# A change to a kernel

A Trainium2 kernel in Tile for eight cores. Each change is traced through the code before it is run; then its result is given, and at the end why.

## The inputs

The reference program's inputs, by name, type and shape, before any split over the cores:

~~~text
x: bfloat16 [128, 128, 256]
adj: bfloat16 [128, 128, 128]
L0_gnn_w_se: bfloat16 [3, 256]
L0_gnn_b_se: bfloat16 [3]
L0_gnn_conv1_w: bfloat16 [256, 256, 1]
L0_gnn_bn1_g: bfloat16 [256]
L0_gnn_bn1_b: bfloat16 [256]
L0_gnn_bn1_m: bfloat16 [256]
L0_gnn_bn1_v: bfloat16 [256]
L0_gnn_conv2_w: bfloat16 [256, 256, 17]
L0_gnn_bn2_g: bfloat16 [256]
L0_gnn_bn2_b: bfloat16 [256]
L0_gnn_bn2_m: bfloat16 [256]
L0_gnn_bn2_v: bfloat16 [256]
L0_gnn_w_msg: bfloat16 [256, 256]
L0_gnn_b_msg: bfloat16 [256]
L0_gnn_w_ih: bfloat16 [768, 512]
L0_gnn_b_ih: bfloat16 [768]
L0_gnn_w_hh: bfloat16 [768, 256]
L0_gnn_b_hh: bfloat16 [768]
L1_gnn_W1: bfloat16 [5, 256, 512]
L1_gnn_b1: bfloat16 [5, 512]
L1_gnn_W2: bfloat16 [5, 512, 256]
L1_gnn_b2: bfloat16 [5, 256]
L1_gnn_fusion_w: bfloat16 [5]
~~~

## The kernel

This version passes the check below. Parts that the changes do not touch are left out, as marked.

~~~python
import numpy as np
import ml_dtypes
import concourse.bass as bass
import concourse.tile as tile
from concourse import mybir
from concourse.replica_groups import get_cc_xor_peer_info
BF = mybir.dt.bfloat16
F32 = mybir.dt.float32
ALU = mybir.AluOpType
ACT = mybir.ActivationFunctionType
AX = mybir.AxisListType
RG = [list(range(8))]
EPS = 1e-5
GROUPS = [list(range(25)), list(range(9)), [0, 9, 10, 11, 12, 13, 14],
          [6, 7, 8, 12, 13, 14], [3, 4, 5, 9, 10, 11]]
GN = [25, 9, 7, 6, 6]
GOFF = [0, 100, 136, 164, 188, 212]
NC_ = 212
def input_shard_spec():
    ax = ("core_a", "core_b", "hbm")
    return {"x": (ax, None, None), "adj": (ax, None, None)}
def _tables():
# ... lines 23 to 36 left out
    t["eye32"] = np.tile(np.eye(32), (4, 1))
# ... lines 38 to 42 left out
    gid = np.array([g for g in range(1, 5) for _ in range(4 * GN[g])])
    g1[:112] = (gid[:, None] == gid[None, :])
    for g in range(1, 5):
        g1[111 + g] = gid == g
# ... lines 47 to 62 left out
def kernel(tc, ins, outs):
    nc = tc.nc
    x, adj, out = ins["x"], ins["adj"], outs[0]
    MM, TR = nc.tensor.matmul, nc.tensor.transpose
    tab_np, toff = _tables()
# ... lines 68 to 70 left out
    with st:
        P = st.enter_context(tc.sbuf_pool(name="persist", bufs=1))
        C_cm = tc.sbuf_pool(name="conv", bufs=1)
        pp = tp = st.enter_context(tc.psum_pool(name="pp", bufs=8))
        tab = P.tile([128, tab_np.shape[1]], BF, name="tab")
        nc.sync.dma_start(out=tab[:, 0:128], in_=tab_d[:, 0:128])
        def T(k):
            o, w = toff[k]
            return tab[:, o:o + w]
        ident = T("ident")
        C = st.enter_context(C_cm)
        C2 = st.enter_context(tc.sbuf_pool(name="conv2", bufs=1))
        CW = st.enter_context(tc.sbuf_pool(name="cwork", bufs=2))
        nat_cm = tc.sbuf_pool(name="nat", bufs=1)
        N = nat_cm.__enter__()
        xt = P.tile([128, 4, 4, 256], BF, name="xt")
        xr = x.rearrange("(j g) (c n) d -> j n (g c) d", g=4, n=32)
        for gh in range(2):
            for j in range(4):
                eng = nc.sync if j % 2 == 0 else nc.scalar
                eng.dma_start(out=xt[32 * j:32 * j + 32, 2 * gh:2 * gh + 2].rearrange("p g c d -> p (g c) d"),
                              in_=xr[j, :, 8 * gh:8 * gh + 8])
        c1_n = C2.tile([128, 2, 256], BF, name="c1_n", offset=25600)
        nc.scalar.dma_start(out=c1_n[:], in_=ins["L0_gnn_conv1_w"].rearrange("(a p) i k -> p a (i k)", p=128))
        c2_n = C2.tile([128, 2, 256, 17], BF, name="c2_n", offset=0)
        nc.scalar.dma_start(out=c2_n[:, 0], in_=ins["L0_gnn_conv2_w"][0:128])
        vecA = P.tile([14, 128], BF, name="vecA")
        vecB = P.tile([40, 128], BF, name="vecB")
        vro = {}
        r = 0
        for nm, w_, pat in (("L0_gnn_bn1_g", 2, "(a p) -> a p"), ("L0_gnn_bn1_b", 2, "(a p) -> a p"),
                            ("L0_gnn_bn1_m", 2, "(a p) -> a p"), ("L0_gnn_bn1_v", 2, "(a p) -> a p"),
                            ("L0_gnn_w_se", 6, "s (k p) -> (s k) p"),
# ... lines 104 to 107 left out
            vro[nm] = r
            src = ins[nm].rearrange(pat, p=128)
            if r < 14:
                nc.gpsimd.dma_start(out=vecA[r:r + w_, :], in_=src)
            else:
                nc.sync.dma_start(out=vecB[r - 14:r - 14 + w_, :], in_=src)
            r += w_
        adjP = P.tile([128, 4, 32], BF, name="adjP")
        ar = adj.rearrange("(j g) n m -> j n g m", g=4)
        for j in range(4):
            nc.sync.dma_start(out=adjP[32 * j:32 * j + 32], in_=ar[j, 0:32, :, 0:32])
        nc.sync.dma_start(out=tab[:, 128:], in_=tab_d[:, 128:])
        nc.sync.dma_start(out=c2_n[:, 1], in_=ins["L0_gnn_conv2_w"][128:256])
        wmsg_n = C2.tile([128, 2, 256], BF, name="wmsg_n", offset=26624)
        nc.sync.dma_start(out=wmsg_n[:], in_=ins["L0_gnn_w_msg"].rearrange("(a p) i -> p a i", p=128))
        msgb = N.tile([128, 256], BF, name="msgb")
        nc.sync.dma_start(out=msgb[:], in_=ins["L0_gnn_b_msg"].rearrange("(o d) -> o d", o=1).broadcast_to([128, 256]))
        bse = P.tile([128, 3], BF, name="bse")
        nc.sync.dma_start(out=bse[:], in_=ins["L0_gnn_b_se"].rearrange("(o d) -> o d", o=1).broadcast_to([128, 3]))
        adj_n = N.tile([128, 8, 2, 128], BF, name="adj_n")
        nc.sync.dma_start(out=adj_n[:], in_=adj.rearrange("b n m -> (b n m)").rearrange("(q p r m) -> p q r m", p=128, r=2, m=128))
        whh_n = N.tile([128, 6, 256], BF, name="whh_n")
        nc.sync.dma_start(out=whh_n[:], in_=ins["L0_gnn_w_hh"].rearrange("(a p) i -> p a i", p=128))
        wih_n = N.tile([128, 6, 512], BF, name="wih_n")
        nc.sync.dma_start(out=wih_n[:], in_=ins["L0_gnn_w_ih"].rearrange("(a p) i -> p a i", p=128))
        w1 = P.tile([128, 5, 2, 512], BF, name="w1")
        w2 = P.tile([128, 5, 4, 256], BF, name="w2")
        fw = P.tile([128, 5], BF, name="fw")
        nc.sync.dma_start(out=fw[:], in_=ins["L1_gnn_fusion_w"].rearrange("(o d) -> o d", o=1).broadcast_to([128, 5]))
        P1 = P.tile([128, 4, NC_], BF, name="P1")
        P2a = P.tile([128, 4, 100], BF, name="P2a")
        P2b = P.tile([128, 4, 112], BF, name="P2b")
        SA = P.tile([128, 4, 256], BF, name="SA")
        SB = P.tile([128, 4, 256], BF, name="SB")
        o_ones, o_g1 = toff["ones"][0], toff["g1"][0]
        b2d = ins["L1_gnn_b2"]
        nc.sync.dma_start(out=P2a[100:101], in_=tab_d[0:1, o_ones:o_ones + 100].unsqueeze(1).broadcast_to([1, 4, 100]))
        nc.sync.dma_start(out=P2b[112:116], in_=tab_d[112:116, o_g1:o_g1 + 112].unsqueeze(1).broadcast_to([4, 4, 112]))
        nc.sync.dma_start(out=SA[100:101], in_=b2d[0:1, :].unsqueeze(1).broadcast_to([1, 4, 256]))
        nc.sync.dma_start(out=SB[112:116], in_=b2d[1:5, :].unsqueeze(1).broadcast_to([4, 4, 256]))
        mhalf = P.tile([128, 20], F32, name="mhalf")
        nc.gpsimd.memset(mhalf[:], -0.5)
        def rsqrt_eps(dst, var, n, shape_tmp):
            t = P.tile([128, n], F32, name=shape_tmp)
            nc.vector.tensor_scalar(out=t[:], in0=var, scalar1=EPS, scalar2=None, op0=ALU.add)
            return nc.gpsimd.tensor_tensor(out=dst, in0=t[:], in1=mhalf[:, 0:n], op=ALU.pow)
        c1p = C.tile([128, 2, 16, 4, 36], BF, name="c1p")
        nc.vector.memset(c1p[:, :, :, :, 0:2], 0.0)
        nc.vector.memset(c1p[:, :, :, :, 34:36], 0.0)
        AL = N.tile([128, 16, 32], BF, name="AL")
        AR = N.tile([128, 16, 32], BF, name="AR")
# ... lines 159 to 162 left out
        flip = [0]
        def evac(dst, src):
            flip[0] ^= 1
            if flip[0]:
                nc.vector.tensor_copy(dst, src)
            else:
                nc.scalar.copy(dst, src)
        def wtrans_unit(nat, na, w, k0, kk, ev=evac):
            ps = pp.tile([128, kk, na * 128], BF, name="wps", tag="pp")
            for k in range(kk):
                for a in range(na):
                    TR(ps[:, k, 128 * a:128 * a + 128], nat[:, a, 128 * (k0 + k):128 * (k0 + k) + 128], ident)
            ev(w[:, k0:k0 + kk, :], ps[:])
        hT = P.tile([128, 2, 16, 128], BF, name="hT")
        st6 = P.tile([128, 16, 6], F32, name="st6")
        mv = P.tile([128, 16, 2], F32, name="mv")
        rstd = P.tile([128, 16], F32, name="rstd")
        nmr = P.tile([128, 16], F32, name="nmr")
        xn = C2.tile([128, 4, 4, 256], BF, name="xn", offset=17408)
        hTv = hT[:].rearrange("p k (h j e) (c n) -> p k h e j c n", h=2, e=2, n=32)
        c1T = P.tile([128, 2, 256], BF, name="c1T")
        wmT = P.tile([128, 2, 256], BF, name="wmT")
        vT = P.tile([128, 54], F32, name="vT")
        bni = P.tile([128, 4], F32, name="bni")
        bsc = P.tile([128, 4], F32, name="bsc")
        bbi = P.tile([128, 4], F32, name="bbi")
        brz = P.tile([128, 4], F32, name="brz")
        wse = P.tile([128, 3, 2], BF, name="wse")
# ... lines 191 to 194 left out
        c2T = C.tile([128, 2, 17, 256], BF, name="c2T")
        ET = mybir.EngineType
        rts = [P.tile([128, 4], F32, name=f"rt{g}") for g in range(4)]
        def ln_stats(g):
            gs = slice(4 * g, 4 * g + 4)
            for c in range(4):
                nc.vector.bn_stats(out=st6[:, 4 * g + c, :], in_=xt[:, g, c, :])
            for c in range(4):
                nc.vector.bn_aggr(out=mv[:, 4 * g + c, :], in_=st6[:, 4 * g + c, :])
            nc.vector.tensor_scalar(out=rts[g][:], in0=mv[:, gs, 1], scalar1=EPS, scalar2=None, op0=ALU.add)
            nc.gpsimd.tensor_tensor(out=rstd[:, gs], in0=rts[g][:], in1=mhalf[:, 0:4], op=ALU.pow)
            if g < 3:
                nc.vector.tensor_scalar(out=nmr[:, gs], in0=mv[:, gs, 0], scalar1=-1.0, scalar2=None, op0=ALU.mult)
                nc.gpsimd.tensor_tensor(out=nmr[:, gs], in0=nmr[:, gs], in1=rstd[:, gs], op=ALU.mult)
        def ln_apply(g):
            for c in range(4):
                i = 4 * g + c
                if g < 3:
                    nc.scalar.activation(out=xn[:, g, c, :], in_=xt[:, g, c, :], func=ACT.Relu, bias=nmr[:, i:i + 1],
                                         scale=rstd[:, i:i + 1])
                else:
                    nc.vector.tensor_scalar(out=xn[:, g, c, :], in0=xt[:, g, c, :], scalar1=mv[:, i, 0:1],
                                            scalar2=rstd[:, i:i + 1], op0=ALU.subtract, op1=ALU.mult)
        def ln_trans(g):
            ps = pp.tile([128, 2, 4, 128], BF, name="tps", tag="pp")
            for c in range(4):
                for k in range(2):
                    TR(ps[:, k, c, :], xn[:, g, c, 128 * k:128 * k + 128], ident)
            return ps
        def ln_evac(g, ps):
            for k in range(2):
                nc.vector.tensor_scalar(out=hTv[:, k, g // 2, g % 2], in0=ps[:, k].rearrange("p c (j n) -> p j c n", n=32),
                                        scalar1=0.0, scalar2=None, op0=ALU.max)
        def bn_pow(i):
            v = vro[("L0_gnn_bn1_v", "L0_gnn_bn2_v")[i]]
            rsqrt_eps(bni[:, 2 * i:2 * i + 2], vT[:, v:v + 2], 2, f"bnt{i}")
        def bn_consts(i):
            q = ("L0_gnn_bn1_", "L0_gnn_bn2_")[i]
            sl = slice(2 * i, 2 * i + 2)
            vv = lambda nm: vT[:, vro[q + nm]:vro[q + nm] + 2]
            nc.vector.tensor_mul(bsc[:, sl], bni[:, sl], vv("g"))
            nc.vector.tensor_mul(bbi[:, sl], bsc[:, sl], vv("m"))
            nc.vector.tensor_sub(bbi[:, sl], vv("b"), bbi[:, sl])
        def conv1_unit(m, h, jp):
            b0 = 8 * h + 4 * jp
            ps = pp.tile([128, 4, 128], F32, name="c1ps", tag="pp")
            for k in range(2):
                MM(ps[:], c1T[:, k, 128 * m:128 * m + 128], hT[:, k, b0:b0 + 4, :], start=k == 0, stop=k == 1)
            return nc.scalar.activation(out=c1p[:, m, b0:b0 + 4, :, 2:34].rearrange("p b f s -> p b s f"),
                                        in_=ps[:].rearrange("p b (s f) -> p b s f", f=4), func=ACT.Relu,
                                        bias=bbi[:, m:m + 1], scale=bsc[:, m:m + 1])
        c2u = [(k, t0) for k in range(2) for t0 in range(0, 17, 4)]
        def c2_unit(eng):
            k, t0 = c2u.pop(0)
            tn = min(4, 17 - t0)
            ps = pp.tile([128, tn, 256], BF, name="c2ps", tag="pp")
            for t in range(tn):
                for a in range(2):
                    TR(ps[:, t, 128 * a:128 * a + 128], c2_n[:, a, 128 * k:128 * k + 128, t0 + t], ident)
            if eng is nc.scalar:
                nc.scalar.copy(c2T[:, k, t0:t0 + tn, :], ps[:])
            else:
                nc.vector.tensor_copy(c2T[:, k, t0:t0 + tn, :], ps[:])
        with tc.manual_schedule(engines={ET.PE, ET.Pool, ET.DVE, ET.Activation}):
            ln_stats(0)
            wtrans_unit(c1_n, 2, c1T, 0, 2, nc.scalar.copy)
            ps = pp.tile([128, 64], BF, name="vps", tag="pp")
            TR(ps[:, 0:14], vecA[:], ident[0:14, 0:14])
            ln_stats(1)
            nc.vector.tensor_copy(vT[:, 0:14], ps[:, 0:14])
# ... lines 265 to 275 left out
            nc.vector.tensor_copy(wse[:], vT[:, vro["w_se"]:vro["w_se"] + 6].rearrange("p (s k) -> p s k", k=2))
            conv1_unit(0, 0, 0)
            pg2 = ln_trans(2)
            conv1_unit(0, 0, 1)
            ln_apply(3)
            ln_evac(2, pg2)
            pg3 = ln_trans(3)
            conv1_unit(1, 0, 0)
            conv1_unit(1, 0, 1)
            ln_evac(3, pg3)
            ps = pp.tile([128, 64], BF, name="vps", tag="pp")
            TR(ps[:, 0:40], vecB[:], ident[0:40, 0:40])
            nc.vector.tensor_copy(vT[:, 14:54], ps[:, 0:40])
            bn_pow(1)
        front = tc.manual_schedule(engines={ET.PE, ET.Pool, ET.DVE, ET.Activation})
        front.__enter__()
        msg = N.tile([128, 16, 256], BF, name="msg")
        def msg_unit(q):
            ps = pp.tile([128, 2, 256], F32, name="mps", tag="pp")
            for i in range(2):
                b = 2 * q + i
                for k in range(2):
                    MM(ps[:, i, :], hT[:, k, b, :], wmT[:, k, :], start=k == 0, stop=k == 1)
            mt = msg[:, 2 * q:2 * q + 2, :]
            nc.vector.tensor_tensor(out=mt, in0=ps[:], in1=msgb[:].unsqueeze(1).broadcast_to([128, 2, 256]), op=ALU.add)
            nc.scalar.activation(out=mt, in_=mt, func=ACT.Relu)
        def s_unit():
            sps = pp.tile([128, 16, 3], F32, name="sps", tag="pp")
            for b in range(16):
                for k in range(2):
                    MM(sps[:, b, :], hT[:, k, b, :], wse[:, :, k], start=k == 0, stop=k == 1)
            yield
            sf = N.tile([128, 16, 3], F32, name="sf")
            nc.vector.tensor_tensor(out=sf[:], in0=sps[:], in1=bse[:].unsqueeze(1).broadcast_to([128, 16, 3]), op=ALU.add)
            yield
            nc.vector.tensor_copy(AR[:, :, 0:3], sf[:])
            yield
            nc.vector.tensor_scalar_mul(AL[:, :, 0:3], AR[:, :, 0:3], 2.0)
            s2 = N.tile([128, 16, 3], F32, name="s2")
            nc.vector.tensor_mul(s2[:], AR[:, :, 0:3], AR[:, :, 0:3])
            yield
            sq = N.tile([128, 16], F32, name="sq")
            nc.vector.reduce_sum(out=sq[:], in_=s2[:], axis=AX.X)
            yield
            sqh = AR[:, :, 5]
            nc.vector.tensor_copy(sqh, sq[:])
            yield
            sql = N.tile([128, 16], F32, name="sql")
            nc.vector.tensor_sub(sql[:], sq[:], sqh)
            yield
            nc.vector.tensor_copy(AR[:, :, 6], sql[:])
            yield
            nc.vector.tensor_scalar_mul(AL[:, :, 3:5], AR[:, :, 5:7], -1.0)
            yield
        ALT = N.tile([128, 4, 128], BF, name="ALT")
        ART = N.tile([128, 4, 128], BF, name="ART")
        E = N.tile([128, 4, 4, 128], BF, name="E")
        At = N.tile([128, 16, 128], BF, name="At")
        nmpT = P.tile([128, 2, 16, 128], BF, name="nmpT")
        def al_unit():
            ps = pp.tile([128, 2, 4, 128], BF, name="aps", tag="pp")
            for q, src in enumerate((AL, AR)):
                for g in range(4):
                    TR(ps[:, q, g, :], src[:, 4 * g:4 * g + 4, :], ident)
            nc.vector.tensor_copy(ALT[:], ps[:, 0])
            nc.scalar.copy(ART[:], ps[:, 1])
        def dist_unit(j):
            ps = pp.tile([128, 4, 128], F32, name="eps", tag="pp")
            sl = slice(32 * j, 32 * j + 32)
            for g in range(4):
                MM(ps[:, g, :], ALT[sl, g, :], ART[sl, g, :], start=True, stop=True, tile_position=(32 * j, 0))
            nc.scalar.activation(out=E[:, :, j, :], in_=ps[:], func=ACT.Exp)
        last_at = [None]
        def adj_unit(h):
            ps = pp.tile([128, 4, 2, 128], BF, name="adps", tag="pp")
            for q in range(4):
                for r in range(2):
                    TR(ps[:, q, r, :], adj_n[:, 2 * q + h, r, :], ident)
            for r in range(2):
                last_at[0] = nc.vector.tensor_mul(
                    At[:, 8 * h:8 * h + 8, :].rearrange("p b (n r) -> p r b n", r=2)[:, r],
                    E[:, 2 * h:2 * h + 2].rearrange("p g j (n r) -> p r (g j) n", r=2)[:, r],
                    ps[:, :, r, :].rearrange("p q (b n) -> p q b n", b=2))
        def nmp_unit(q, k):
            ps = pp.tile([128, 4, 128], F32, name="nps", tag="pp")
            for i in range(4):
                b = 4 * q + i
                MM(ps[:, i, :], msg[:, b, 128 * k:128 * k + 128], At[:, b, :], start=True, stop=True)
            evac(nmpT[:, k, 4 * q:4 * q + 4, :], ps[:])
        wihT = P.tile([128, 4, 768], BF, name="wihT")
        whhT = P.tile([128, 2, 768], BF, name="whhT")
        sel = T("sel")
        adjE = N.tile([128, 4, 32], BF, name="adjE")
        t5 = N.tile([128, 5, 4, 32], BF, name="t5")
        deg = N.tile([128, 20], F32, name="deg")
        dz = N.tile([128, 20], F32, name="dz")
        dinv = N.tile([128, 20], F32, name="dinv")
        Bn = N.tile([128, 20, 32], BF, name="Bn")
        BD = N.tile([128, 20, 4, 32], BF, name="BD")
        nw1 = P.tile([128, 1], F32, name="nw1")
        fe = P.tile([128, 5], F32, name="fe")
        nw0 = fe[:, 0:1]
        def deg_unit():
            nc.vector.tensor_tensor(out=adjE[:], in0=adjP[:], in1=T("eye32").unsqueeze(1).broadcast_to([128, 4, 32]), op=ALU.add)
            nc.vector.tensor_tensor(out=t5[:], in0=adjE[:].unsqueeze(1).broadcast_to([128, 5, 4, 32]),
                                    in1=T("pmask").rearrange("p (a m) -> p a m", m=32).unsqueeze(2).broadcast_to([128, 5, 4, 32]),
                                    op=ALU.mult)
            nc.vector.reduce_sum(out=deg[:], in_=t5[:].rearrange("p a g m -> p (a g) m"), axis=AX.X)
            nc.vector.tensor_scalar(out=dz[:], in0=deg[:], scalar1=0.0, scalar2=None, op0=ALU.is_equal)
            nc.vector.tensor_add(deg[:], deg[:], dz[:])
            nc.gpsimd.tensor_tensor(out=dinv[:], in0=deg[:], in1=mhalf[:], op=ALU.pow)
        def bd_unit():
            with tc.issue_after(last_at[0].ins):
                nc.vector.tensor_scalar(out=dz[:], in0=dz[:], scalar1=-1.0, scalar2=1.0, op0=ALU.mult, op1=ALU.add)
                nc.vector.tensor_mul(dinv[:], dinv[:], dz[:])
                nc.vector.tensor_tensor(out=Bn[:], in0=t5[:].rearrange("p a g m -> p (a g) m"),
                                        in1=dinv[:].unsqueeze(2).broadcast_to([128, 20, 32]), op=ALU.mult)
                for j in range(4):
                    nc.vector.tensor_scalar(out=BD[:, :, j, :], in0=Bn[:], scalar1=T("bmask")[:, j:j + 1], scalar2=None, op0=ALU.mult)
                fmx = N.tile([128, 1], F32, name="fmx")
                nc.vector.reduce_max(out=fmx[:], in_=fw[:], axis=AX.X)
                nfm = N.tile([128, 1], F32, name="nfm")
                nc.vector.tensor_scalar_mul(nfm[:], fmx[:], -1.0)
                nc.scalar.activation(out=fe[:], in_=fw[:], func=ACT.Exp, bias=nfm[:, 0:1])
                fs = N.tile([128, 1], F32, name="fs")
                nc.vector.reduce_sum(out=fs[:], in_=fe[:], axis=AX.X)
                fr = N.tile([128, 1], F32, name="fr")
                nc.vector.reciprocal(fr[:], fs[:])
                nc.vector.tensor_scalar(out=fe[:], in0=fe[:], scalar1=fr[:, 0:1], scalar2=None, op0=ALU.mult)
                fi = N.tile([128, 5], F32, name="fi")
                nc.vector.tensor_mul(fi[:], fe[:], T("ind"))
                nc.vector.reduce_sum(out=nw1[:], in_=fi[:], axis=AX.X)
        def p1_unit(hf):
            dv3 = dinv[:].rearrange("p (a g) -> p a g", g=4)
            ps = pp.tile([128, 2, 256], F32, name="p1ps", tag="pp")
            for i in range(2):
                for a in range(5):
                    MM(ps[:, i, GOFF[a]:GOFF[a + 1]], BD[:, 4 * a + 2 * hf + i, :, :], sel[:, GOFF[a]:GOFF[a + 1]],
                       start=True, stop=True)
            for a in range(5):
                w_ = GOFF[a + 1] - GOFF[a]
                nc.vector.tensor_tensor(out=P1[:, 2 * hf:2 * hf + 2, GOFF[a]:GOFF[a + 1]], in0=ps[:, :, GOFF[a]:GOFF[a + 1]],
                                        in1=dv3[:, a, 2 * hf:2 * hf + 2].unsqueeze(2).broadcast_to([128, 2, w_]), op=ALU.mult)
        def p2_unit():
            ps = pp.tile([128, 4, 128], F32, name="p2ps", tag="pp")
            for g in range(4):
                MM(ps[0:100, g, 0:100], sel[:, 0:100], P1[:, g, 0:100], start=True, stop=True)
            nc.scalar.copy(P2a[0:100], ps[0:100, :, 0:100])
            ps = pp.tile([128, 4, 128], F32, name="p3ps", tag="pp")
            for g in range(4):
                MM(ps[0:112, g, 0:112], sel[:, 100:212], P1[:, g, 100:212], start=True, stop=True)
            nc.vector.tensor_tensor(out=P2b[0:112], in0=ps[0:112, :, 0:112],
                                    in1=T("g1")[0:112].unsqueeze(1).broadcast_to([112, 4, 112]), op=ALU.mult)
        xcT = P.tile([128, 2, 16, 128], BF, name="xcT")
        V, G = nc.vector, nc.gpsimd
        lo, hi = slice(0, 35), slice(1, 36)
        foff = {nm: 20480 + 2304 * i for i, nm in enumerate(
            ("E11", "E31", "E10", "E30", "F12", "F32", "F11", "F31", "F13", "F33"))}
        FT = {}
        def X(f, h):
            return c1p[:, :, 8 * h:8 * h + 8, f, :]
        def ftile(nm):
            if nm not in FT:
                FT[nm] = C2.tile([128, 2, 16, 36], BF, name=nm, offset=foff[nm])
            return FT[nm]
        def fsub(nm, h, a, b, w, eng):
            eng.tensor_tensor(out=ftile(nm)[:, :, 8 * h:8 * h + 8, 0:w], in0=a, in1=b, op=ALU.subtract)
        def fh(nm, h):
            return ftile(nm)[:, :, 8 * h:8 * h + 8, :]
        def f_e11(h): fsub("E11", h, X(2, h), X(3, h), 36, G)
        def f_e31(h): fsub("E31", h, X(0, h)[..., hi], X(3, h)[..., lo], 35, G)
        def f_e10(h): fsub("E10", h, X(0, h), X(1, h), 36, G)
        def f_e30(h): fsub("E30", h, X(2, h), X(1, h), 36, G)
        def f_12(h): fsub("F12", h, X(1, h)[..., lo], X(3, h)[..., lo], 35, V)
        def f_32(h): fsub("F32", h, X(1, h)[..., hi], X(3, h)[..., lo], 35, V)
        def f_11(h): fsub("F11", h, fh("E10", h)[..., lo], fh("E11", h)[..., lo], 35, V)
        def f_31(h): fsub("F31", h, fh("E10", h)[..., hi], fh("E11", h)[..., lo], 35, V)
        def f_13(h): fsub("F13", h, fh("E30", h)[..., lo], fh("E31", h)[..., lo], 35, V)
        def f_33(h): fsub("F33", h, fh("E30", h)[..., hi], fh("E31", h)[..., lo], 35, V)
        fname = {(1, 2): "F12", (3, 2): "F32", (2, 1): "E11", (1, 1): "F11", (3, 1): "F31", (2, 3): "E31",
                 (1, 3): "F13", (3, 3): "F33"}
        wt = c2T[:, :, 0:16, :].rearrange("p k (a t) o -> p t k a o", t=4)
        Wt = {(1, 1): wt[:, 0], (1, 3): wt[:, 1], (3, 1): wt[:, 2], (3, 3): wt[:, 3]}
        woff = {"w21": 0, "w23": 4096, "w22": 8192, "w12": 12288, "w32": 16384}
        def wadd(j, a, b, eng, ks=(0, 1)):
            nm = f"w{j[0]}{j[1]}"
            if j not in Wt:
                Wt[j] = C2.tile([128, 2, 4, 256], BF, name=nm, offset=woff[nm])[:]
            for k in ks:
                eng.tensor_tensor(out=Wt[j][:, k], in0=a[:, k], in1=b[:, k], op=ALU.add)
        def prod(h, j1, j0):
            ps = pp.tile([128, 2, 8, 32], F32, name="cps", tag="pp")
            hs = slice(8 * h, 8 * h + 8)
            for m in range(2):
                f = X(3, h) if (j1, j0) == (2, 2) else fh(fname[j1, j0], h)
                ops = [(Wt[j1, j0][:, k, a, 128 * m:128 * m + 128], f[:, k, :, a:a + 32])
                       for k in range(2) for a in range(4)]
                if j1 != 2 and j0 != 2:
                    q = (j1 - 1) + (j0 - 1) // 2
                    ops += [(c2T[:, k, 16, 128 * m:128 * m + 128], c1p[:, k, hs, q, 4:36]) for k in range(2)]
                for i, (l, r_) in enumerate(ops):
                    MM(ps[:, m], l, r_, start=i == 0, stop=i == len(ops) - 1)
            return ps
        def wtile(nm):
            return CW.tile([128, 2, 8, 32], F32, name=nm, bufs=1 if nm[0] == "w" else 2)
        hph = hT[:].rearrange("p k b (s f) -> p f k b s", f=4)
        xph = xcT[:].rearrange("p k b (s f) -> p f k b s", f=4)
        def conv2(h):
            hs = slice(8 * h, 8 * h + 8)
            def scaled_add(out, ps, t):
                for m in range(2):
                    V.scalar_tensor_tensor(out=out[:, m], in0=ps[:, m], scalar=bsc[:, 2 + m:3 + m], in1=t[:, m],
                                           op0=ALU.mult, op1=ALU.add)
            ps = prod(h, 2, 2)
            a22 = wtile("a22")
            for m in range(2):
                nc.scalar.activation(out=a22[:, m], in_=ps[:, m], func=ACT.Copy, scale=bsc[:, 2 + m:3 + m])
            yield
            ws = {}
            for j0 in (1, 3):
                q0 = (j0 - 1) // 2
                ps = prod(h, 2, j0)
                vq = wtile("vq")
                scaled_add(vq, ps, a22)
                for q1 in range(2):
                    ws[q1, q0] = wtile(f"w{q1}{q0}")
                    G.tensor_tensor(out=ws[q1, q0][:], in0=vq[:], in1=hph[:, 2 * q1 + q0, :, hs], op=ALU.add)
                yield
            for j1 in (1, 3):
                q1 = (j1 - 1) // 2
                ps = prod(h, j1, 2)
                for q0 in range(2):
                    scaled_add(ws[q1, q0], ps, ws[q1, q0])
                yield
                for j0 in (1, 3):
                    q0 = (j0 - 1) // 2
                    ps = prod(h, j1, j0)
                    y = ws[q1, q0]
                    scaled_add(y, ps, y)
                    for m in range(2):
                        nc.scalar.activation(out=xph[:, 2 * q1 + q0, m, hs], in_=y[:, m], func=ACT.Relu, bias=bbi[:, 2 + m:3 + m])
                    yield
        def run(gen, n=99):
            for _ in range(n):
                if next(gen, gen) is gen:
                    return
        def wsums(ks):
            wadd((2, 1), wt[:, 0], wt[:, 2], V, ks)
            wadd((2, 3), wt[:, 1], wt[:, 3], V, ks)
            wadd((2, 2), Wt[2, 1], Wt[2, 3], V, ks)
        sg = s_unit()
        run(sg, 1)
        f_e11(0)
        f_e31(0)
        c2_unit(nc.vector)
        run(sg, 2)
        conv1_unit(0, 1, 0)
        c2_unit(nc.vector)
        run(sg, 2)
        deg_unit()
        conv1_unit(0, 1, 1)
        c2_unit(nc.vector)
        run(sg, 1)
        bn_consts(1)
        run(sg, 1)
        conv1_unit(1, 1, 0)
        c2_unit(nc.scalar)
        run(sg, 1)
        conv1_unit(1, 1, 1)
        c2_unit(nc.vector)
        run(sg)
        wtrans_unit(wmsg_n, 2, wmT, 0, 2, nc.scalar.copy)
        c2_unit(nc.vector)
        c2_unit(nc.scalar)
        wsums((0,))
        c2_unit(nc.vector)
        c2_unit(nc.scalar)
        c2_unit(nc.vector)
        al_unit()
        nc.scalar.dma_start(out=w1[:], in_=ins["L1_gnn_W1"].rearrange("g (k p) e -> p g k e", p=128))
        nc.scalar.dma_start(out=w2[:], in_=ins["L1_gnn_W2"].rearrange("g (k p) e -> p g k e", p=128))
        wsums((1,))
        for j in range(4):
            dist_unit(j)
        wadd((1, 2), wt[:, 0], wt[:, 1], G)
        cA = conv2(0)
        run(cA, 1)
        front.__exit__(None, None, None)
        st.enter_context(tc.manual_schedule(engines={ET.PE, ET.Pool}))
        f_e10(0)
        f_12(0)
        nc.vector.tensor_add(brz[:], vT[:, vro["L0_gnn_b_ih"]:vro["L0_gnn_b_ih"] + 4],
                             vT[:, vro["L0_gnn_b_hh"]:vro["L0_gnn_b_hh"] + 4])
        adj_unit(0)
        msg_unit(0)
        run(cA, 1)
        msg_unit(1)
        msg_unit(2)
        msg_unit(3)
        run(cA, 1)
        f_e30(0)
        f_32(0)
        f_11(0)
        adj_unit(1)
        wadd((3, 2), wt[:, 2], wt[:, 3], G)
        for k in range(2):
            wtrans_unit(whh_n, 6, whhT, k, 1)
        run(cA, 1)
        bd_unit()
        f_13(0)
        for k in range(2):
            wtrans_unit(wih_n, 6, wihT, k, 1)
        run(cA, 1)
        f_31(0)
        for k in range(2, 4):
            wtrans_unit(wih_n, 6, wihT, k, 1)
        for k in range(2):
            nmp_unit(0, k)
        run(cA, 1)
        f_33(0)
        f_e11(1)
        f_e31(1)
        for k in range(2):
            nmp_unit(1, k)
        msg_unit(4)
        run(cA, 1)
        p1_unit(0)
        msg_unit(5)
        f_e10(1)
        f_e30(1)
        run(cA, 1)
        msg_unit(6)
        msg_unit(7)
        p1_unit(1)
        f_12(1)
        f_32(1)
        run(cA)
        for q in range(2, 4):
            for k in range(2):
                nmp_unit(q, k)
        p2_unit()
        for f in (f_11, f_13, f_31, f_33):
            f(1)
        nat_cm.__exit__(None, None, None)
        W = tc.sbuf_pool(name="work", bufs=2, reuse_waits="tile")
        W = st.enter_context(W)
        L = st.enter_context(tc.sbuf_pool(name="late", bufs=1, reuse_waits="tile"))
        D = st.enter_context(tc.tile_pool(name="obuf", bufs=1, space=bass.MemoryType.DRAM))
        pieces = [(0, 1, 1), (0, 0, 1), (0, 2, 1), (0, 3, 1), (1, 1, 1), (1, 0, 1), (1, 2, 1), (1, 3, 1)]
        obs = [D.tile([32, 2 * n, 32, 256], BF, name=f"ob{i}") for i, (h, c, n) in enumerate(pieces)]
# ... lines 626 to 628 left out
        def gather_out(i, fin):
            h, c, n = pieces[i]
            ob = obs[i]
            for arm in tc.SwitchCoreId([ET.Pool, ET.SP], n=128):
                r = arm.logical % 8
                if r:
                    peer = get_cc_xor_peer_info(arm.logical, r, node_id_4=arm.node_id_4)
                    cc.remote_dma(ob[4 * r:4 * r + 4].rearrange("j e n d -> j n e d"), fin,
                                  remote_sem=cc.sems[i], pid=peer.peer_pid, routing_id=peer.peer_routing_id,
                                  dma_engine_mask=peer.peer_dma_mask)
                else:
                    cc.wait_entry_barrier(synchronizes=[ob[:]])
                    for e in range(2):
                        for q in range(n):
                            c_ = c + q
                            nc.sync.dma_start(out=own[:, 2 * h + e, 32 * c_:32 * c_ + 32], in_=fin[:, e * n + q, :])
                    cnt = sum(get_cc_xor_peer_info(arm.logical + q, q, node_id_4=arm.node_id_4).peer_dma_mask.bit_count()
                              for q in range(1, 8))
                    cc.wait_inc(cc.sems[i], cnt, acquire=[ob[:]])
                    nc.sync.dma_start(out=ov[4:, 2 * h:2 * h + 2, 32 * c:32 * (c + n)].rearrange("q g n d -> q g (n d)"),
                                      in_=ob[4:].rearrange("q (g e) n d -> q g (e n d)", g=2))
        oTs = {}
        def gates(h, c, n, m):
            hs = slice(8 * h, 8 * h + 8)
            ns = slice(32 * c, 32 * (c + n))
            if m == 0:
                oTs[h, c] = W.tile([128, 2, 2, n, 4, 32], BF, name=f"oT{n}")
            oT = oTs[h, c]
            rhs = [xcT[:, 0, hs, ns], xcT[:, 1, hs, ns], nmpT[:, 0, hs, ns], nmpT[:, 1, hs, ns]]
            hh = [hT[:, 0, hs, ns], hT[:, 1, hs, ns]]
            def gate(off, ih, wh):
                ps = pp.tile([128, 8, 32 * n], F32, name="gps", tag="pp")
                o = off + 128 * m
                ops = []
                if wh:
                    ops += [(whhT[:, k, o:o + 128], hh[k]) for k in range(2)]
                if ih:
                    ops += [(wihT[:, k, o:o + 128], rhs[k]) for k in (2, 3, 0, 1)]
                for q, (l, r_) in enumerate(ops):
                    MM(ps[:], l, r_, start=q == 0, stop=q == len(ops) - 1)
                return ps
            w_ = lambda nm, dt: W.tile([128, 8, 32 * n], dt, name=f"{nm}{n}")
            pr = gate(0, True, True)
            rr = w_("rr", BF)
            nc.scalar.activation(out=rr[:], in_=pr[:], func=ACT.Sigmoid, bias=brz[:, m:m + 1])
            yield
            pn = gate(512, False, True)
            t1 = w_("t1", F32)
            nc.vector.scalar_tensor_tensor(out=t1[:], in0=pn[:], scalar=bhn[:, m:m + 1], in1=rr[:],
                                           op0=ALU.add, op1=ALU.mult)
            yield
            pi = gate(512, True, False)
            nc.vector.tensor_add(t1[:], pi[:], t1[:])
            nn = w_("nn", BF)
            nc.scalar.activation(out=nn[:], in_=t1[:], func=ACT.Tanh, bias=bin_[:, m:m + 1])
            dd = w_("dd", BF)
            nc.vector.tensor_sub(dd[:], hh[m], nn[:])
# ... lines 686 to 695 left out
        def finish(h, c, n):
            oT = oTs[h, c]
            ps = pp.tile([128, 2, n, 256], BF, name="ops", tag="pp")
# ... lines 699 to 703 left out
            if c == 0:
                x1s[h] = L.tile([128, 2, 256], F32, name="x1f")
                nc.vector.tensor_add(x1s[h][:], ps[:, :, 0], xt[:, 2 * h:2 * h + 2, 0])
                q0 = 1
            if n > q0:
                fin = W.tile([128, 2, n - q0, 256], BF, name=f"fin{n - q0}")
                nc.vector.tensor_add(fin[:], ps[:, :, q0:], xt[:, 2 * h:2 * h + 2, c + q0:c + n])
                return fin[:].rearrange("p e q d -> p (e q) d")
        def l1(h):
            x1f = x1s[h]
            gs = [2 * h, 2 * h + 1]
            s6 = L.tile([128, 2, 6], F32, name="s6")
            m2 = L.tile([128, 2, 2], F32, name="m2")
            rs = L.tile([128, 2], F32, name="rs")
# ... lines 718 to 721 left out
            nm = L.tile([128, 2], F32, name="nm")
            nc.vector.scalar_tensor_tensor(out=nm[:], in0=m2[:, :, 0], scalar=-1.0, in1=rs[:], op0=ALU.mult, op1=ALU.mult)
            h2 = L.tile([128, 2, 256], BF, name="h2")
# ... lines 725 to 728 left out
            hm = L.tile([128, 2, 2, NC_], BF, name="hm")
            H1 = L.tile([128, 4, 2, NC_], BF, name="H1")
            S2T = L.tile([128, 2, 2, NC_], BF, name="S2T")
            for k in range(2):
                ps = pp.tile([128, 2, NC_], F32, name="hmps", tag="pp")
# ... lines 734 to 737 left out
            for a in range(5):
                w_ = GOFF[a + 1] - GOFF[a]
                cs = slice(GOFF[a], GOFF[a + 1])
                for em in range(4):
                    ps = pp.tile([128, 2, w_], F32, name="h1ps", tag="pp")
# ... lines 743 to 752 left out
            for a in range(5):
                w_ = GOFF[a + 1] - GOFF[a]
                cs = slice(GOFF[a], GOFF[a + 1])
                ps = pp.tile([128, 2, 2, w_], F32, name="s2ps", tag="pp")
# ... lines 757 to 761 left out
            fin0 = L.tile([128, 2, 256], BF, name="fin0")
            x1s[h, "fin"] = fin0
            ra, rb = {}, {}
            def trans(e):
                g = gs[e]
                ps = pp.tile([128, 2, 256], BF, name="stps", tag="pp")
                for k in range(2):
                    TR(ps[0:100, 0, 128 * k:128 * k + 128], S2T[:, k, e, 0:100], ident)
                    TR(ps[0:112, 1, 128 * k:128 * k + 128], S2T[:, k, e, 100:212], ident)
                nc.vector.tensor_copy(SA[0:100, g, :], ps[0:100, 0])
                nc.scalar.copy(SB[0:112, g, :], ps[0:112, 1])
            def mix(e):
                g = gs[e]
                p2 = pp.tile([128, 2, 256], F32, name="m2ps", tag="pp")
                MM(p2[0:100, 0, :], P2a[0:101, g, :], SA[0:101, g, :], start=True, stop=True)
                MM(p2[0:112, 1, :], P2b[0:116, g, :], SB[0:116, g, :], start=True, stop=True)
                ra[e] = L.tile([128, 256], BF, name=f"ra{e}")
                rb[e] = L.tile([128, 256], BF, name=f"rb{e}")
                nc.scalar.activation(out=ra[e][0:100], in_=p2[0:100, 0, :], func=ACT.Relu, scale=nw0[0:100])
                nc.vector.tensor_scalar(out=rb[e][0:112], in0=p2[0:112, 1, :], scalar1=nw1[0:112], scalar2=0.0,
                                        op0=ALU.mult, op1=ALU.max)
            def scat(e):
                p3 = pp.tile([128, 256], F32, name="scps", tag="pp")
                MM(p3[:], T("scat0")[0:100, :], ra[e][0:100], start=True, stop=False)
                MM(p3[:], T("scat1")[0:112, :], rb[e][0:112], start=False, stop=True)
                nc.vector.tensor_add(fin0[:, e, :], p3[:], x1f[:, e, :])
# ... lines 788 to 797 left out
        def send(h, c, fin):
            gather_out(idx[h, c], fin)
# ... lines 800 to 876 left out
~~~

## The check

Each version is built for the chip and then run in the instruction-level simulator with its race detector on. The run must end, and the outputs must be finite and agree with the reference within bounds. A version can fail by a data race, a semaphore race, a deadlock, NaN or inf, wrong values, a read of memory that it has not written, or a refusal by the build. The simulator fills memory that was never written with NaN and refuses most reads of bytes that still belong to an earlier tile. Tile gives a tile its slot at its first write; tiles of one tag take their slots in the order in which the code first writes them, while other ready work may be reordered; a deadlock over slots is found when the kernel is built.

## Change 1, to the kernel above

~~~diff
--- before.py
+++ after.py
@@ -94,6 +94,7 @@
         nc.scalar.dma_start(out=c1_n[:], in_=ins["L0_gnn_conv1_w"].rearrange("(a p) i k -> p a (i k)", p=128))
         c2_n = C2.tile([128, 2, 256, 17], BF, name="c2_n", offset=0)
         nc.scalar.dma_start(out=c2_n[:, 0], in_=ins["L0_gnn_conv2_w"][0:128])
+        nc.sync.dma_start(out=c2_n[:, 1], in_=ins["L0_gnn_conv2_w"][128:256])
         vecA = P.tile([14, 128], BF, name="vecA")
         vecB = P.tile([40, 128], BF, name="vecB")
         vro = {}
@@ -117,7 +118,6 @@
         for j in range(4):
             nc.sync.dma_start(out=adjP[32 * j:32 * j + 32], in_=ar[j, 0:32, :, 0:32])
         nc.sync.dma_start(out=tab[:, 128:], in_=tab_d[:, 128:])
-        nc.sync.dma_start(out=c2_n[:, 1], in_=ins["L0_gnn_conv2_w"][128:256])
         wmsg_n = C2.tile([128, 2, 256], BF, name="wmsg_n", offset=26624)
         nc.sync.dma_start(out=wmsg_n[:], in_=ins["L0_gnn_w_msg"].rearrange("(a p) i -> p a i", p=128))
         msgb = N.tile([128, 256], BF, name="msgb")
@@ -243,18 +243,17 @@
             return nc.scalar.activation(out=c1p[:, m, b0:b0 + 4, :, 2:34].rearrange("p b f s -> p b s f"),
                                         in_=ps[:].rearrange("p b (s f) -> p b s f", f=4), func=ACT.Relu,
                                         bias=bbi[:, m:m + 1], scale=bsc[:, m:m + 1])
-        c2u = [(k, t0) for k in range(2) for t0 in range(0, 17, 4)]
-        def c2_unit(eng):
-            k, t0 = c2u.pop(0)
-            tn = min(4, 17 - t0)
-            ps = pp.tile([128, tn, 256], BF, name="c2ps", tag="pp")
-            for t in range(tn):
+        def c2_unit(eng, k, r):
+            ps = pp.tile([128, 4 if r < 4 else 2, 256], BF, name="c2ps", tag="pp")
+            for t in range(4 if r < 4 else 2):
                 for a in range(2):
-                    TR(ps[:, t, 128 * a:128 * a + 128], c2_n[:, a, 128 * k:128 * k + 128, t0 + t], ident)
+                    kk, tap = (k, r + 4 * t) if r < 4 else (t, 16)
+                    TR(ps[:, t, 128 * a:128 * a + 128], c2_n[:, a, 128 * kk:128 * kk + 128, tap], ident)
+            dst = c2T[:, k, r:16:4, :] if r < 4 else c2T[:, :, 16, :]
             if eng is nc.scalar:
-                nc.scalar.copy(c2T[:, k, t0:t0 + tn, :], ps[:])
+                nc.scalar.copy(dst, ps[:])
             else:
-                nc.vector.tensor_copy(c2T[:, k, t0:t0 + tn, :], ps[:])
+                nc.vector.tensor_copy(dst, ps[:])
         with tc.manual_schedule(engines={ET.PE, ET.Pool, ET.DVE, ET.Activation}):
             ln_stats(0)
             wtrans_unit(c1_n, 2, c1T, 0, 2, nc.scalar.copy)
@@ -430,7 +429,7 @@
         V, G = nc.vector, nc.gpsimd
         lo, hi = slice(0, 35), slice(1, 36)
         foff = {nm: 20480 + 2304 * i for i, nm in enumerate(
-            ("E11", "E31", "E10", "E30", "F12", "F32", "F11", "F31", "F13", "F33"))}
+            ("E11", "E31", "F12", "F32", "E10", "E30", "F11", "F31", "F13", "F33"))}
         FT = {}
         def X(f, h):
             return c1p[:, :, 8 * h:8 * h + 8, f, :]
@@ -442,9 +441,9 @@
             eng.tensor_tensor(out=ftile(nm)[:, :, 8 * h:8 * h + 8, 0:w], in0=a, in1=b, op=ALU.subtract)
         def fh(nm, h):
             return ftile(nm)[:, :, 8 * h:8 * h + 8, :]
-        def f_e11(h): fsub("E11", h, X(2, h), X(3, h), 36, G)
+        def f_e11(h): fsub("E11", h, X(2, h), X(3, h), 36, G if h else V)
         def f_e31(h): fsub("E31", h, X(0, h)[..., hi], X(3, h)[..., lo], 35, G)
-        def f_e10(h): fsub("E10", h, X(0, h), X(1, h), 36, G)
+        def f_e10(h): fsub("E10", h, X(0, h), X(1, h), 36, G if h else V)
         def f_e30(h): fsub("E30", h, X(2, h), X(1, h), 36, G)
         def f_12(h): fsub("F12", h, X(1, h)[..., lo], X(3, h)[..., lo], 35, V)
         def f_32(h): fsub("F32", h, X(1, h)[..., hi], X(3, h)[..., lo], 35, V)
@@ -486,34 +485,51 @@
                 for m in range(2):
                     V.scalar_tensor_tensor(out=out[:, m], in0=ps[:, m], scalar=bsc[:, 2 + m:3 + m], in1=t[:, m],
                                            op0=ALU.mult, op1=ALU.add)
+            ws = {}
+            if h == 0:
+                for j1, j0 in ((1, 1), (3, 1), (1, 3), (3, 3)):
+                    q1, q0 = (j1 - 1) // 2, (j0 - 1) // 2
+                    ps = prod(h, j1, j0)
+                    ws[q1, q0] = wtile(f"w{q1}{q0}")
+                    scaled_add(ws[q1, q0], ps, hph[:, 2 * q1 + q0, :, hs])
+                    yield
             ps = prod(h, 2, 2)
             a22 = wtile("a22")
             for m in range(2):
                 nc.scalar.activation(out=a22[:, m], in_=ps[:, m], func=ACT.Copy, scale=bsc[:, 2 + m:3 + m])
             yield
-            ws = {}
             for j0 in (1, 3):
                 q0 = (j0 - 1) // 2
                 ps = prod(h, 2, j0)
                 vq = wtile("vq")
                 scaled_add(vq, ps, a22)
                 for q1 in range(2):
+                    if h == 0:
+                        y = ws[q1, q0]
+                        G.tensor_tensor(out=y[:], in0=vq[:], in1=y[:], op=ALU.add)
+                        continue
                     ws[q1, q0] = wtile(f"w{q1}{q0}")
                     G.tensor_tensor(out=ws[q1, q0][:], in0=vq[:], in1=hph[:, 2 * q1 + q0, :, hs], op=ALU.add)
                 yield
             for j1 in (1, 3):
                 q1 = (j1 - 1) // 2
                 ps = prod(h, j1, 2)
+                def relu(q0):
+                    for m in range(2):
+                        nc.scalar.activation(out=xph[:, 2 * q1 + q0, m, hs], in_=ws[q1, q0][:, m], func=ACT.Relu,
+                                             bias=bbi[:, 2 + m:3 + m])
                 for q0 in range(2):
                     scaled_add(ws[q1, q0], ps, ws[q1, q0])
+                    if h == 0:
+                        relu(q0)
                 yield
+                if h == 0:
+                    continue
                 for j0 in (1, 3):
                     q0 = (j0 - 1) // 2
                     ps = prod(h, j1, j0)
-                    y = ws[q1, q0]
-                    scaled_add(y, ps, y)
-                    for m in range(2):
-                        nc.scalar.activation(out=xph[:, 2 * q1 + q0, m, hs], in_=y[:, m], func=ACT.Relu, bias=bbi[:, 2 + m:3 + m])
+                    scaled_add(ws[q1, q0], ps, ws[q1, q0])
+                    relu(q0)
                     yield
         def run(gen, n=99):
             for _ in range(n):
@@ -524,92 +540,88 @@
             wadd((2, 3), wt[:, 1], wt[:, 3], V, ks)
             wadd((2, 2), Wt[2, 1], Wt[2, 3], V, ks)
         sg = s_unit()
-        run(sg, 1)
+        cA = conv2(0)
+        last = [None]
+        c2_unit(nc.vector, 0, 0)
+        c2_unit(nc.scalar, 1, 0)
+        c2_unit(nc.vector, 0, 4)
+        f_e10(0)
         f_e11(0)
-        f_e31(0)
-        c2_unit(nc.vector)
-        run(sg, 2)
-        conv1_unit(0, 1, 0)
-        c2_unit(nc.vector)
-        run(sg, 2)
-        deg_unit()
-        conv1_unit(0, 1, 1)
-        c2_unit(nc.vector)
-        run(sg, 1)
+        f_11(0)
         bn_consts(1)
         run(sg, 1)
+        conv1_unit(0, 1, 0)
+        c2_unit(nc.vector, 0, 2)
+        f_31(0)
+        f_e31(0)
+        run(cA, 1)
+        c2_unit(nc.scalar, 1, 2)
+        conv1_unit(0, 1, 1)
+        f_e30(0)
+        run(cA, 1)
+        c2_unit(nc.vector, 0, 1)
+        f_13(0)
         conv1_unit(1, 1, 0)
-        c2_unit(nc.scalar)
-        run(sg, 1)
+        c2_unit(nc.scalar, 1, 1)
+        run(sg, 3)
         conv1_unit(1, 1, 1)
-        c2_unit(nc.vector)
+        run(cA, 1)
+        f_33(0)
+        c2_unit(nc.vector, 0, 3)
+        run(sg, 3)
+        c2_unit(nc.scalar, 1, 3)
+        wadd((1, 2), wt[:, 0], wt[:, 1], G)
+        run(cA, 1)
+        wsums((0,))
+        wtrans_unit(wmsg_n, 2, wmT, 0, 2, nc.scalar.copy)
         run(sg)
-        wtrans_unit(wmsg_n, 2, wmT, 0, 2, nc.scalar.copy)
-        c2_unit(nc.vector)
-        c2_unit(nc.scalar)
-        wsums((0,))
-        c2_unit(nc.vector)
-        c2_unit(nc.scalar)
-        c2_unit(nc.vector)
+        wsums((1,))
         al_unit()
         nc.scalar.dma_start(out=w1[:], in_=ins["L1_gnn_W1"].rearrange("g (k p) e -> p g k e", p=128))
         nc.scalar.dma_start(out=w2[:], in_=ins["L1_gnn_W2"].rearrange("g (k p) e -> p g k e", p=128))
-        wsums((1,))
-        for j in range(4):
-            dist_unit(j)
-        wadd((1, 2), wt[:, 0], wt[:, 1], G)
-        cA = conv2(0)
+        for q in range(2):
+            msg_unit(q)
         run(cA, 1)
         front.__exit__(None, None, None)
         st.enter_context(tc.manual_schedule(engines={ET.PE, ET.Pool}))
-        f_e10(0)
-        f_12(0)
         nc.vector.tensor_add(brz[:], vT[:, vro["L0_gnn_b_ih"]:vro["L0_gnn_b_ih"] + 4],
                              vT[:, vro["L0_gnn_b_hh"]:vro["L0_gnn_b_hh"] + 4])
-        adj_unit(0)
-        msg_unit(0)
+        for j in range(4):
+            dist_unit(j)
+        for k in range(2):
+            wtrans_unit(whh_n, 6, whhT, k, 1)
+        deg_unit()
         run(cA, 1)
-        msg_unit(1)
         msg_unit(2)
         msg_unit(3)
+        adj_unit(0)
+        wadd((3, 2), wt[:, 2], wt[:, 3], G)
         run(cA, 1)
-        f_e30(0)
+        for k in range(2):
+            wtrans_unit(wih_n, 6, wihT, k, 1)
+        f_12(0)
         f_32(0)
-        f_11(0)
         adj_unit(1)
-        wadd((3, 2), wt[:, 2], wt[:, 3], G)
         for k in range(2):
-            wtrans_unit(whh_n, 6, whhT, k, 1)
+            nmp_unit(0, k)
         run(cA, 1)
         bd_unit()
-        f_13(0)
-        for k in range(2):
-            wtrans_unit(wih_n, 6, wihT, k, 1)
-        run(cA, 1)
-        f_31(0)
+        f_e11(1)
+        f_e31(1)
         for k in range(2, 4):
             wtrans_unit(wih_n, 6, wihT, k, 1)
         for k in range(2):
-            nmp_unit(0, k)
-        run(cA, 1)
-        f_33(0)
-        f_e11(1)
-        f_e31(1)
-        for k in range(2):
             nmp_unit(1, k)
-        msg_unit(4)
-        run(cA, 1)
-        p1_unit(0)
-        msg_unit(5)
+        run(cA)
         f_e10(1)
         f_e30(1)
-        run(cA, 1)
-        msg_unit(6)
-        msg_unit(7)
-        p1_unit(1)
         f_12(1)
         f_32(1)
-        run(cA)
+        for q in range(4, 8):
+            msg_unit(q)
+            if q == 5:
+                p1_unit(0)
+        p1_unit(1)
         for q in range(2, 4):
             for k in range(2):
                 nmp_unit(q, k)
~~~

### Trace

1. Hunks in order.
 - Load of `c2_n[:, 1]` moves earlier on the sync queue.
 - `c2_unit` takes (k, r): one residue class of taps, or tap 16 for both k; PSUM tag "pp", output `c2T`.
 - `foff` is reordered: F12/F32 take slots 2 and 3, E10/E30 slots 4 and 5 of `C2`.
 - E11 and E10 of half 0 move from Pool to VectorE.
 - `conv2(0)` computes its four odd-odd products first, into `w00`..`w11` (pool `CW`), then adds the others.
 - The front schedule and the part after it are reordered: `sg`, `cA`, `c2_unit`, `wsums`, `msg_unit`, `dist_unit`, `deg_unit`.

2. The moved load. Bytes 0..17408 of `C2` hold `c2_n` (2·256·17·2). The two loads write different `a` halves, and no other `C2` tile touches those bytes before the first `w` tile. Every `c2_unit` reads both halves, and all nine come later in the code. Nothing depends on the old position.

3. `c2_unit` coverage. For r < 4 the taps are r, r+4, r+8, r+12, and `dst` is `c2T[:, k, r:16:4, :]`, shape [128, 4, 256], as is `ps`. For r = 4, `t` serves as k, so `ps[:, t]` holds tap 16 of k = t, and `dst` is `c2T[:, :, 16, :]`, [128, 2, 256]. The calls are (0,0), (1,0), (0,4), (0,2), (1,2), (0,1), (1,1), (0,3), (1,3). That is 4 residues × 2 k plus tap 16: 17 taps for both k. `ps` is at most 4·256·2 = 2048 bytes, one bank. Transposes write aligned runs of 128 bf16, an even count, so the two-slots-per-word rule the Trainium skill gives on its PSUM page is met.

4. Does the weight view match? `wt` splits the 16 taps as `(a t)` with t = 4, so `wt[:, r]` is taps 4a + r, exactly residue r. (1,1) needs r=0, (1,3) r=1, (3,1) r=2, (3,3) r=3.

5. `C2` bytes. xn 17408..25600, c1_n 25600..26624, wmsg_n 26624..27648. New tiles of 2304 bytes: E11 20480..22784, E31 22784..25088, F12 25088..27392, F32 27392..29696, E10 29696..32000, E30 32000..34304, F11 34304..36608, F31, F13, F33 up to 43520, the old top.
 Could an early tile cover live bytes? E11 and E31 lie on xn; its last readers, the transposes of `ln_trans(3)`, are before the front part. E10, E30, F11, F31, F13 and F33 start past 27648, so they do not meet wmsg_n, which is still unread when they are written. F12 and F32 do cover wmsg_n, but `f_12(0)` and `f_32(0)` come after `wtrans_unit(wmsg_n, ...)`. The swap of names is what makes the early E10 write safe.

6. The `w` tiles. w21 0, w23 4096, w22 8192, w12 12288, w32 16384..20480, over c2_n and the start of xn. The first to be written is w12, by `wadd((1, 2), ...)`, directly after the ninth `c2_unit`. No transpose of `c2_n` follows it. w32 stops at 20480, where E11 starts.

7. First trips of `cA`, producers against readers.
 - Trip 1, (1,1): F11 from E10 and E11, all three on VectorE before it; weights (0,0), (1,0); tap 16 from (0,4); c1p half 0 from the four `conv1_unit(m, 0, jp)`. `scaled_add` reads `bsc[:, 2:4]`, written by `bn_consts(1)` just above; its `bni` comes from `bn_pow(1)` in the earlier block.
 - Trip 2, (3,1): F31 written; (0,2) and (1,2) issued.
 - Trip 3, (1,3): F13 from E30 and E31, both issued on Pool before `f_13(0)`; (0,1), (1,1) issued.
 - Trip 4, (3,3): `f_33(0)`, (0,3), (1,3) issued.
 Each read has its writer earlier in the code.

8. Later trips. Trip 5, (2,2): both `wsums` halves precede it, so w22 is whole; input is `X(3, 0)`. Trip 6, (2,1): E11 and w21. Trip 7, (2,3): E31 (35 columns; a + 32 ≤ 35) and w23. Trip 8, (1,2): `f_12(0)` and w12 precede. The last, (3,2): `f_32(0)` and `wadd((3, 2))` precede. Five yields remain after trip 4, and `run(cA)` drains the generator.

9. Is the sum the same? Old: hph + a22 + s·(2,j0) + s·(j1,2) + s·(j1,j0), then Relu. New: s·(j1,j0) + hph, then += vq with vq = s·(2,j0) + a22, then += s·(j1,2), then `relu(q0)`. The terms agree and accumulate in F32. `hph[:, 2 * q1 + q0, :, hs]` is [128, 2, 8, 32], so `t[:, m]` matches `ps[:, m]`. Only `in0` is in PSUM, so the limit of one PSUM tensor input that the Trainium skill states for VectorE (PSUM page) holds. Pool's `y` add reads SBUF only. The closure `relu` reads q1 and is called in the same turn; half 1 keeps its old order through `ws`.

10. `CW` slots. `w00`..`w11` have one buffer each and are first written in trips 1 to 4 instead of later. Could half 1 wait on them for ever? `run(cA)` finishes every Relu of half 0 in the printed code; where half 1 starts is left out, but nothing in half 0 waits on half 1.

11. PSUM slots, eight in "pp". `sps` is the longest holder: written at `run(sg, 1)`, read at the first `run(sg, 3)`. Between are conv1, c2, cps, c2, conv1, cps, c2, conv1(1,1,0), c2(1,1): nine. Does TensorE then wait on a VectorE read that itself waits on TensorE? The eighth, conv1(1,1,0), may at worst need the slot of `sps`. VectorE's work before `sf` is f_13 and the evacuations up to c2(0,1), all from earlier TensorE work or Pool's E30/E31. ScalarE's copy for c2(1,1) is not ahead of `sf` on VectorE. The chain ends; no cycle.

12. Other front orders. Pool runs E31, E30, w12; w12 waits for c2(1,3) on TensorE, and TensorE's work before that needs only E31 and E30 from Pool, issued ahead. The yields of `sg` sum 1 + 3 + 3 + rest, covering all eight before `al_unit`. `wmT` is made before `msg_unit(0)`.

13. After the front. `dist_unit` for all j precedes `adj_unit(0)`; `nmp_unit(0)` and `(1)` read msg 0..7 from units 0 to 3 and At 0..7 from `adj_unit(0)`. `bd_unit` follows `adj_unit(1)`, so `last_at[0]` is set, and follows `deg_unit`. `p1_unit` follows `bd_unit`. msg units 4 to 7 precede `nmp_unit(2)` and `(3)`. E11, E31, E10 and E30 of half 1 precede the final f_11..f_33 loop, and all conv1 units of half 1 precede them. The unused `last` is harmless.

14. Weighing. No fault was met. The riskiest new access is the early E10/E30 writes while wmsg_n is live; the reordered `foff` tuple closes it, with w12 placed after `c2_unit(nc.scalar, 1, 3)` closing the other overlay. Remaining doubt lies in the left-out lines and in slot order. The forecast is a pass.

Verdict before the run: it passes the check (chance of passing: 85 in 100).

### Result

The version passed the check.

## Why change 1 passed

A near version deadlocked:

~~~text
concourse.bass_interp.DeadlockException: Deadlock detected!
Tile E30_494 (needed by I-495, InstTensorTensor from kernel.py::441) is waiting for a slot of tag 'offset=27392 bytes=2304 bufs=1 align_bytes=32' of pool 'conv2' (bufs=1); live tiles on the bytes of that tag's free slots: wmsg_n_148.
Tile E10_396 (needed by I-397, InstTensorTensor from kernel.py::441) is waiting for a slot of tag 'offset=25088 bytes=2304 bufs=1 align_bytes=32' of pool 'conv2' (bufs=1); live tiles on the bytes of that tag's free slots: wmsg_n_148.
If tiles on the same bytes must be live at the same time, give one of them other bytes, for example with offset= or a larger ring window.
[cut]
~~~

From that version to this one:

~~~diff
--- before.py
+++ after.py
@@ -430,5 +430,5 @@
         lo, hi = slice(0, 35), slice(1, 36)
         foff = {nm: 20480 + 2304 * i for i, nm in enumerate(
-            ("E11", "E31", "E10", "E30", "F12", "F32", "F11", "F31", "F13", "F33"))}
+            ("E11", "E31", "F12", "F32", "E10", "E30", "F11", "F31", "F13", "F33"))}
         FT = {}
         def X(f, h):
@@ -549,4 +549,5 @@
         f_e11(0)
         f_11(0)
+        bn_consts(1)
         run(sg, 1)
         conv1_unit(0, 1, 0)
@@ -557,5 +558,4 @@
         c2_unit(nc.scalar, 1, 2)
         conv1_unit(0, 1, 1)
-        bn_consts(1)
         f_e30(0)
         run(cA, 1)
~~~

The easiest place to break was the overlay of the f tiles on `wmsg_n` in pool `conv2`. `wmsg_n` holds bytes 26624..27648 until `wtrans_unit(wmsg_n, ...)` reads it. The change writes E10 and E30 before that transpose.

In the near version the `foff` tuple put E10 at 25088..27392 and E30 at 27392..29696. Both overlap `wmsg_n`. The message says the same: E10 waits on 'offset=25088', E30 on 'offset=27392', with `wmsg_n_148` live. The rule, from the message, is that a tile waits for its bytes while another tile on them is live.

The cycle is likely this: E10 on VectorE waits for the transposes of `wmsg_n`, while those follow, in TensorE's hand-set order, the `cA` products that read F11 and so E10.

The new tuple gives those two slots to F12 and F32, whose `f_12(0)` and `f_32(0)` come after `wtrans_unit(wmsg_n, ...)`. E10 and E30 move to 29696..34304, past 27648.

The near diff also moves `bn_consts(1)` ahead of the first `run(cA, 1)`. `scaled_add` in that trip reads `bsc[:, 2 + m:3 + m]`, which only `bn_consts(1)` writes, so the old place had the reader first. The message does not mention it; that move alone is not run.

On a chip. No chip run of this version is shown, and a pass in the simulator leaves that open.

The trace in hindsight. The forecast was right. Step 5 decided it: its byte ranges recount correctly and it names the tuple swap as what makes the early E10 write safe. Step 7 closes the other near difference, placing `bn_consts(1)` before trip 1.
False is a count in step 12: `s_unit` has nine yields, not eight; `run(sg)` still drains them all before `al_unit`. Step 11's list of nine PSUM tiles recounts correctly, but it leaves `f_31(0)` out of VectorE's work before `sf`; that reads only E10 and E11, both from VectorE, so no cycle follows from it.
The pass settles the slot-order doubt for this build. Step 10's end rested on left-out lines for half 1.

To carry over. When tiles placed by `offset=` are written earlier than before, compare their byte ranges with every tile still unread there, and check that the reader which frees those bytes does not itself wait for the new write.
